# A change to a kernel

A Trainium2 kernel in Tile for eight cores. Each change is traced through the code before it is run; then its result is given, and at the end why.

## The inputs

From the reference program:

~~~python
kernel_name = 'mk_xattn_ffn_d1_seqx_r4_076a68'
~~~

The reference program's inputs, by name, type and shape, before any split over the cores:

~~~text
x: bfloat16 [4, 512, 1024]
ctx_4096: bfloat16 [4, 64, 1024]
L0_xattn_Wq: bfloat16 [1536, 1024]
L0_xattn_Wk: bfloat16 [384, 1024]
L0_xattn_Wv: bfloat16 [384, 1024]
L0_xattn_Wo: bfloat16 [1024, 1536]
L0_ffn_gate_w: bfloat16 [1024, 8]
L0_ffn_up_w: bfloat16 [1024, 2048]
L0_ffn_down_w: bfloat16 [2048, 1024]
L0_ffn_fc1_w: bfloat16 [1024, 512]
L0_ffn_fc2_w: bfloat16 [512, 1024]
L0_ffn_expert_w: bfloat16 [512, 512]
L0_ffn_ln_gamma: bfloat16 [1024]
L0_ffn_ln_beta: bfloat16 [1024]
~~~

## The kernel

This version passes the check below.

~~~python
from concourse import mybir
import concourse.bass as bass
from concourse.masks import make_identity
from concourse.replica_groups import get_cc_xor_peer_info
BF = mybir.dt.bfloat16
F32 = mybir.dt.float32
I32 = mybir.dt.int32
ALU = mybir.AluOpType
AF = mybir.ActivationFunctionType
POOL = mybir.EngineType.Pool
PE, SP = mybir.EngineType.PE, mybir.EngineType.SP
EPS = 1e-5
SCALE = 96.0 ** -0.5
ALL = [list(range(8))]
ARMS = 256
SAFE_LO, SAFE_HI = 1e-30, 1e30
def input_shard_spec():
    return {
        "x": (("core_a", "core_b"), "hbm", None),
        "ctx_4096": (("core_a", "core_b"), "hbm", None),
    }
def route(arm, xor):
    p = get_cc_xor_peer_info(arm.logical, xor, node_id_4=arm.node_id_4)
    return dict(pid=p.peer_pid, routing_id=p.peer_routing_id, dma_engine_mask=p.peer_dma_mask)
def kernel(tc, ins, outs):
    nc = tc.nc
    x, ctx = ins["x"], ins["ctx_4096"]
    Wq, Wk, Wv, Wo = (ins["L0_xattn_" + n] for n in ("Wq", "Wk", "Wv", "Wo"))
    gate_w, up_w, down_w, fc1_w, fc2_w, exp_w, gamma, beta = (
        ins["L0_ffn_" + n]
        for n in ("gate_w", "up_w", "down_w", "fc1_w", "fc2_w", "expert_w", "ln_gamma", "ln_beta")
    )
    out = outs[0]
    with (
        tc.sbuf_pool(name="w", bufs=1) as wp,
        tc.sbuf_pool(name="a", bufs=1) as ap,
        tc.sbuf_pool(name="t", bufs=2) as tp,
        tc.psum_pool(name="psb", bufs=2) as psb,
        tc.psum_pool(name="pss", bufs=4) as pss,
        tc.manual_schedule(engines={PE, SP}),
    ):
        wsrc = wp.tile([128, 512], BF, name="wsrc")
        nc.vector.memset(wsrc[:], 0.0)
        eps = wp.tile([128, 1], F32, name="eps")
        nc.vector.memset(eps[:], EPS)
        warm = pss.tile([128, 512], F32, name="sm")
        for _ in range(11):
            nc.tensor.matmul(warm[:], lhsT=wsrc[:, :128], rhs=wsrc[:], start=True, stop=True)
        wdst = wp.tile([128, 1], F32, name="wdst")
        nc.scalar.activation(wdst[:], eps[:], AF.Sqrt)
        xo = ap.tile([128, 2, 1024], BF, name="xo")
        for t in range(2):
            for n in range(2):
                cs = slice(n * 512, n * 512 + 512)
                (nc.sync if n == 0 else nc.scalar).dma_start(out=xo[:, t, cs], in_=x[0, t * 128 : t * 128 + 128, cs])
        hT = ap.tile([128, 8, 288], BF, name="hT")
        nc.sync.dma_start_transpose(out=hT[:, :, 256:288], in_=ctx[0])
        def load_T(w, rows, name, tag=None, width=None, cuts=()):
            n = w.shape[1] // 128
            full = wp.tile([128, width or n * rows], BF, name=name, tag=tag or name)
            t = full[:, : n * rows].rearrange("p (k r) -> p k r", r=rows)
            wfull[name] = full
            for a, b in zip((0,) + cuts, cuts + (rows,)):
                nc.sync.dma_start_transpose(out=t[:, :, a:b], in_=w[a:b, :])
                marks.append(t[0:1, 0, b - 1 : b])
            return t
        def load_N(w, name, pieces=1, tag=None):
            n = w.shape[0] // 128
            t = wp.tile([128, n, w.shape[1]], BF, name=name, tag=tag or name)
            for i in range(pieces):
                a, b = i * n // pieces, (i + 1) * n // pieces
                nc.sync.dma_start(out=t[:, a:b, :], in_=w[a * 128 : b * 128, :].rearrange("(k p) n -> p k n", p=128))
            return t
        wfull, marks = {}, []
        WkT = load_T(Wk, 384, "WkT")
        WvT = load_T(Wv, 384, "WvT")
        WqT = load_T(Wq, 1536, "WqT", tag="bigA", width=16384, cuts=(384, 768))
        ident = wp.tile([128, 128], BF, name="ident")
        make_identity(nc, ident[:])
        onef = wp.tile([128, 1], F32, name="onef")
        nc.vector.memset(onef[:], 1.0)
        ones = wp.tile([128, 128], BF, name="ones")
        nc.gpsimd.memset(ones[:], 1.0)
        V = nc.vector
        def rsqrt(var, r):
            nc.scalar.activation(r, var, AF.Sqrt, bias=eps[:, 0:1])
            V.reciprocal(r, r)
        def ln_stats(srcs):
            st = tp.tile([128, len(srcs), 6], F32, name="st")
            for i, s in enumerate(srcs):
                V.bn_stats(out=st[:, i, :], in_=s)
            mv = tp.tile([128, 2], F32, name="mv")
            V.bn_aggr(out=mv[:], in_=st[:].rearrange("p a b -> p (a b)"))
            r = tp.tile([128, 1], F32, name="r")
            rsqrt(mv[:, 1:2], r[:])
            return mv, r
        cnt = [0]
        def evac(o, i):
            cnt[0] += 1
            (nc.vector.tensor_copy if cnt[0] % 2 else nc.scalar.copy)(o, i)
        def ln(src):
            mv, r = ln_stats([src[:, :512], src[:, 512:]])
            xn = tp.tile([128, 1024], BF, name="xn")
            V.tensor_scalar(
                out=xn[:], in0=src, scalar1=mv[:, 0:1], scalar2=r[:, 0:1], op0=ALU.subtract, op1=ALU.mult
            )
            return xn
        def tr(xn, dst, cp=evac):
            for g in range(2):
                pt = pss.tile([128, 4, 128], BF, name="sm")
                for j in range(4):
                    nc.tensor.transpose(pt[:, j, :], xn[:, (4 * g + j) * 128 : (4 * g + j + 1) * 128], ident[:])
                cp(dst[:, 4 * g : 4 * g + 4, :], pt[:])
        for t in range(2):
            tr(ln(xo[:, t, :]), hT[:, :, t * 128 : (t + 1) * 128])
        PIECES = [(0, 0, 96, 0, 0), (0, 96, 32, 1, 0), (1, 0, 32, 1, 32), (1, 32, 32, 1, 64), (1, 64, 64, 2, 0),
                  (2, 0, 32, 2, 64), (2, 32, 32, 3, 0), (2, 64, 32, 3, 32), (2, 96, 32, 3, 64)]
        def proj96(WT, base, dst, n, w, dve):
            ps = pss.tile([128, 512], F32, name="sm")
            for k in range(8):
                nc.tensor.matmul(
                    ps[:, :n],
                    lhsT=WT[:, k, base + 128 * w : base + 128 * w + 128],
                    rhs=hT[:, k, 0:n],
                    start=(k == 0),
                    stop=(k == 7),
                )
            for tl, p0, c, h, d0 in PIECES:
                if tl == w:
                    (nc.vector.tensor_copy if h in dve else nc.scalar.copy)(dst[d0 : d0 + c, h, 0:n], ps[p0 : p0 + c, :n])
        kT = ap.tile([96, 4, 288], BF, name="kT")
        kO = ap.tile([96, 4, 288], BF, name="kO")
        vT = ap.tile([128, 2, 4, 97], BF, name="vT")
        vO = ap.tile([128, 2, 4, 97], BF, name="vO")
        vC = ap.tile([128, 4, 97], BF, name="vC")
        for w in range(3):
            proj96(WkT, 0, kT, 288, w, (0, 2))
        nc.gpsimd.memset(vT[:, :, :, 96:97], 1.0)
        nc.gpsimd.memset(vC[:], 0.0)
        for g in range(4):
            lo = 32 * (g % 2)
            nc.gpsimd.memset(vC[lo : lo + 32, g, 96:97], 1.0)
        for t in range(2):
            ps = pss.tile([128, 512], F32, name="sm")
            for k in range(8):
                nc.tensor.matmul(
                    ps[:, :384], lhsT=hT[:, k, t * 128 : (t + 1) * 128], rhs=WvT[:, k, :], start=(k == 0), stop=(k == 7)
                )
            evac(vT[:, t, :, 0:96], ps[:, :384].rearrange("p (h d) -> p h d", d=96))
        ps = pss.tile([128, 512], F32, name="sm")
        for k in range(8):
            for g in range(4):
                nc.tensor.matmul(
                    ps[32 * g : 32 * g + 32, :96],
                    lhsT=hT[:, k, 256:288],
                    rhs=WvT[:, k, 96 * g : 96 * g + 96],
                    start=(k == 0),
                    stop=(k == 7),
                    tile_position=(0, 32 * g),
                )
        for g in range(4):
            lo = 32 * (g % 2)
            evac(vC[lo : lo + 32, g, 0:96], ps[32 * g : 32 * g + 32, :96])
        nc.scalar.activation(wdst[0:96, :], kT[:, 3, 0:1], AF.Exp)
        for m in marks:
            nc.gpsimd.tensor_copy(kO[0:1, 0, 0:1], m[0:1])
        with tc.collective(replica_groups=ALL, shared_outs=[kO[:], vO[:], vC[64:128]], sems=2, alternate_barrier_sems=True) as cc:
            for arm in tc.SwitchCoreId([POOL], n=ARMS):
                r = route(arm, 1)
                n = r["dma_engine_mask"].bit_count()
                cc.remote_dma(kO[:], kT[:], remote_sem=cc.sems[0], **r)
                cc.remote_dma(vC[64:128], vC[0:64], remote_sem=cc.sems[1], **r)
                cc.remote_dma(vO[:], vT[:], remote_sem=cc.sems[1], **r)
                cc.wait_inc(cc.sems[0], n, acquire=[kO[:]])
                cc.wait_inc(cc.sems[1], 2 * n, acquire=[vO[:], vC[64:128]])
        wfull["WoT"] = wp.tile([128, 16384], BF, name="WoT", tag="bigB")
        WoT = wfull["WoT"][:, :12288].rearrange("p (k r) -> p k r", r=1024)
        nc.gpsimd.tensor_copy(WoT[0:1, 0, 0:1], kO[0:1, 0, 0:1])
        nc.gpsimd.tensor_copy(WoT[0:1, 0, 0:1], vO[0:1, 0, 0, 0:1])
        for a in (0, 512):
            nc.sync.dma_start_transpose(out=WoT[:, :, a : a + 512], in_=Wo[a : a + 512, :])
        nc.gpsimd.memset(wfull["WoT"][:, 12288:16384], 0.0)
        up = wp.tile([128, 8, 2048], BF, name="up")
        fc1 = wp.tile([128, 8, 512], BF, name="fc1")
        nc.sync.dma_start(out=fc1[:], in_=fc1_w[:, :].rearrange("(k p) n -> p k n", p=128))
        gw = load_N(gate_w, "gw")
        for i in range(2):
            nc.sync.dma_start(
                out=up[:, 4 * i : 4 * i + 4, :], in_=up_w[512 * i : 512 * i + 512, :].rearrange("(k p) n -> p k n", p=128)
            )
        ex = load_N(exp_w, "ex")
        fc2 = load_N(fc2_w, "fc2")
        gb = wp.tile([128, 2, 1024], BF, name="gb", tag="WvT")
        gam, bet = gb[:, 0, :], gb[:, 1, :]
        gs = {f: ap.tile([128, 1024 // f], BF, name="gs%d" % f) for f in (4,)}
        nc.sync.dma_start(out=gam, in_=gamma[:].unsqueeze(0).to_broadcast([128, 1024]))
        nc.sync.dma_start(out=bet, in_=beta[:].unsqueeze(0).to_broadcast([128, 1024]))
        for f, g in gs.items():
            n, w = 128 // f, 1024 // f
            for j in range(f):
                nc.sync.dma_start(
                    out=g[n * j : n * j + n, :], in_=gamma[w * j : w * j + w].unsqueeze(0).to_broadcast([n, w])
                )
        dn = load_N(down_w, "dn", 2, tag="bigA")
        qT = ap.tile([128, 16, 256], BF, name="qT")[0:96]
        oT = ap.tile([128, 12, 256], BF, name="oT")
        rcs = ap.tile([128, 32], F32, name="rcs")
        P, PT, OB = {}, {}, {}
        def Q(g, w):
            proj96(WqT, 384 * g, qT[:, 4 * g : 4 * g + 4, :], 256, w, ((0, 2), (0, 1, 2), range(4), range(4))[g])
        def S(g, t):
            if t % 2 == 0:
                P[g, t // 2] = tp.tile([128, 2, 1024], BF, name="P", bufs=6)
            src = kT if t < 2 else kO
            ps = psb.tile([128, 2, 512], F32, name="big")
            for j in range(2):
                nc.tensor.matmul(
                    ps[:, j, :],
                    lhsT=src[:, g, (t % 2) * 128 : (t % 2) * 128 + 128],
                    rhs=qT[:, 4 * g + 2 * j : 4 * g + 2 * j + 2, :],
                    start=True,
                    stop=True,
                )
            nc.scalar.activation(P[g, t // 2][:, t % 2, :], ps[:].rearrange("p a b -> p (a b)"), AF.Exp, scale=SCALE)
        def T(g0):
            pt = PT[g0] = PT[g0 + 1] = tp.tile([128, 1024], BF, name="pt")
            ps = psb.tile([128, 2, 512], F32, name="big")
            for j in range(2):
                for i in range(4):
                    g = g0 + i % 2
                    nc.tensor.matmul(
                        ps[32 * i : 32 * i + 32, j, :],
                        lhsT=(kT if i < 2 else kO)[:, g, 256:288],
                        rhs=qT[:, 4 * g + 2 * j : 4 * g + 2 * j + 2, :],
                        start=True,
                        stop=True,
                        tile_position=(0, 32 * i),
                    )
            nc.scalar.activation(pt[:], ps[:].rearrange("p a b -> p (a b)"), AF.Exp, scale=SCALE)
        def AV(g, q):
            ps = pss.tile([128, 512], F32, name="sm")
            for h in range(4):
                c0 = h * 256 + q * 128
                o = ps[:, h * 97 : h * 97 + 97]
                for t in range(4):
                    vv = (vT if t < 2 else vO)[:, t % 2, g, :]
                    nc.tensor.matmul(
                        o, lhsT=P[g, t // 2][:, t % 2, c0 : c0 + 128], rhs=vv, start=(t == 0), stop=False
                    )
                nc.tensor.matmul(o, lhsT=PT[g][:, c0 : c0 + 128], rhs=vC[:, g, :], start=False, stop=True)
            pv = ps[:, 0:388].rearrange("p (h d) -> p h d", d=97)
            rc = rcs[:, 8 * g + 4 * q : 8 * g + 4 * q + 4].unsqueeze(2)
            nc.vector.reciprocal(rc, pv[:, :, 96:97])
            ob = OB[g, q] = tp.tile([128, 384], BF, name="ob", bufs=3)
            nc.vector.tensor_tensor(
                out=ob[:].rearrange("p (h d) -> p h d", d=96),
                in0=pv[:, :, 0:96],
                in1=rc.to_broadcast([128, 4, 96]),
                op=ALU.mult,
            )
        def OT(g, q):
            pt2 = pss.tile([128, 3, 128], BF, name="sm")
            for j in range(3):
                nc.tensor.transpose(pt2[:, j, :], OB[g, q][:, 128 * j : 128 * j + 128], ident[:])
            V.tensor_copy(oT[:, 3 * g : 3 * g + 3, q * 128 : q * 128 + 128], pt2[:])
        Q(0, 0), Q(0, 1), Q(0, 2)
        Q(1, 0), Q(1, 1), S(0, 0), Q(1, 2), S(0, 1)
        Q(2, 0), Q(2, 1), S(1, 0), Q(2, 2), S(1, 1), Q(3, 0)
        T(0), S(0, 2), Q(3, 1), S(0, 3), Q(3, 2), S(1, 2), AV(0, 0), S(1, 3), AV(0, 1), OT(0, 0)
        S(2, 0), OT(0, 1), AV(1, 0), S(2, 1), S(2, 2), AV(1, 1), S(2, 3), OT(1, 0), T(2), OT(1, 1)
        S(3, 0), AV(2, 0), S(3, 1), AV(2, 1), S(3, 2), OT(2, 0), S(3, 3), OT(2, 1)
        okm = ap.tile([128, 2, 32], F32, name="okm")
        bad = ap.tile([1, 1], I32, name="bad")
        def guard():
            V.tensor_scalar(out=okm[:, 0, :], in0=rcs[:], scalar1=SAFE_LO, scalar2=None, op0=ALU.is_gt)
            V.scalar_tensor_tensor(
                out=okm[:, 1, :], in0=rcs[:], scalar=SAFE_HI, in1=okm[:, 0, :], op0=ALU.is_lt, op1=ALU.mult
            )
        def guard_sum():
            ps = pss.tile([128, 512], F32, name="sm")
            nc.tensor.matmul(ps[0:1, 0:32], lhsT=onef[:], rhs=okm[:, 1, :], start=True, stop=True)
            n = tp.tile([1, 1], F32, name="nok")
            V.tensor_reduce(out=n[:], in_=ps[0:1, 0:32], axis=mybir.AxisListType.X, op=ALU.add)
            V.tensor_scalar(out=bad[:], in0=n[:], scalar1=4095.5, scalar2=None, op0=ALU.is_lt)
        def flat(t):
            return t.rearrange("p a b -> p (a b)")
        def exact_attention():
            qf, kf, of = flat(qT[:]), flat(kT[:]), flat(kO[:])
            vf = [t.rearrange("p a b -> p (a b)") for t in (vT[:, 0], vT[:, 1], vC[:], vO[:, 0], vO[:, 1])]
            o4 = oT[:].rearrange("p (g j) c -> p g j c", j=3)
            with tc.For_i(0, 4, 2) as g0, tc.For_i(0, 256, 128) as q0:
                obs = [tp.tile([128, 384], BF, name="ob", bufs=3) for _ in range(2)]
                with tc.For_i(0, 4, 1) as h:
                    for par in range(2):
                        g = g0 + par
                        ps = [pss.tile([128, 512], F32, name="sm") for _ in range(2)]
                        ql = qf[:, bass.ds(g * 1024 + q0 + h * 256, 128)]
                        nc.tensor.matmul(ps[0][:, :288], lhsT=ql, rhs=kf[:, bass.ds(g * 288, 288)], start=True, stop=True)
                        nc.tensor.matmul(ps[1][:, :288], lhsT=ql, rhs=of[:, bass.ds(g * 288, 288)], start=True, stop=True)
                        mx = tp.tile([128, 3], F32, name="mx")
                        V.tensor_reduce(out=mx[:, 0:1], in_=ps[0][:, :288], axis=mybir.AxisListType.X, op=ALU.max)
                        V.tensor_reduce(out=mx[:, 1:2], in_=ps[1][:, :288], axis=mybir.AxisListType.X, op=ALU.max)
                        V.tensor_tensor(out=mx[:, 2:3], in0=mx[:, 0:1], in1=mx[:, 1:2], op=ALU.max)
                        V.tensor_scalar(out=mx[:, 2:3], in0=mx[:, 2:3], scalar1=-SCALE, scalar2=None, op0=ALU.mult)
                        pf = tp.tile([128, 2048], BF, name="pf", tag="P", bufs=6)
                        p, pT = pf[:, 0:640], pf[:, 640:1280].rearrange("p (t q) -> p t q", t=5)
                        c = 256 + 32 * par
                        V.memset(p[:, 256:384], 0.0)
                        for o, i in (
                            (p[:, 0:256], ps[0][:, :256]),
                            (p[:, c : c + 32], ps[0][:, 256:288]),
                            (p[:, c + 64 : c + 96], ps[1][:, 256:288]),
                            (p[:, 384:640], ps[1][:, :256]),
                        ):
                            nc.scalar.activation(o, i, AF.Exp, bias=mx[:, 2:3], scale=SCALE)
                        for t0, n in ((0, 3), (3, 2)):
                            pt = pss.tile([128, 4, 128], BF, name="sm")
                            for t in range(n):
                                nc.tensor.transpose(pt[:, t, :], p[:, (t0 + t) * 128 : (t0 + t + 1) * 128], ident[:])
                            V.tensor_copy(pT[:, t0 : t0 + n, :], pt[:, 0:n, :])
                        po = pss.tile([128, 512], F32, name="sm")
                        for t, v in enumerate(vf):
                            nc.tensor.matmul(
                                po[:, :97], lhsT=pT[:, t, :], rhs=v[:, bass.ds(g * 97, 97)], start=(t == 0), stop=(t == 4)
                            )
                        rc = tp.tile([128, 1], F32, name="rc1")
                        V.reciprocal(rc[:], po[:, 96:97])
                        V.tensor_scalar(
                            out=obs[par][:, bass.ds(h * 96, 96)],
                            in0=po[:, 0:96],
                            scalar1=rc[:, 0:1],
                            scalar2=None,
                            op0=ALU.mult,
                        )
                for par in range(2):
                    pt2 = pss.tile([128, 3, 128], BF, name="sm")
                    for j in range(3):
                        nc.tensor.transpose(pt2[:, j, :], obs[par][:, 128 * j : 128 * j + 128], ident[:])
                    V.tensor_copy(o4[:, bass.ds(g0 + par, 1), :, bass.ds(q0, 128)], pt2[:].unsqueeze(1))
        x1 = [tp.tile([128, 1024], F32, name="x1", tag="P", bufs=6) for _ in range(2)]
        nT = ap.tile([128, 8, 256], BF, name="nT", tag="hT")
        rwb = ap.tile([128, 256], F32, name="rwb")
        xn2 = [None, None]
        def wo(q, ps, n, cs):
            for c in cs:
                nc.tensor.matmul(
                    ps,
                    lhsT=oT[:, c, q * 128 : q * 128 + 128],
                    rhs=WoT[:, c, n * 512 : n * 512 + 512],
                    start=(c == 0),
                    stop=(c == 11),
                )
        st2 = [tp.tile([128, 2, 6], F32, name="st2") for _ in range(2)]
        def add_x(q, ps, n):
            cs = slice(n * 512, n * 512 + 512)
            V.tensor_tensor(out=x1[q][:, cs], in0=ps, in1=xo[:, q, cs], op=ALU.add)
            V.bn_stats(out=st2[q][:, n, :], in_=x1[q][:, cs])
        def ln2(q):
            mv = tp.tile([128, 2], F32, name="mv")
            V.bn_aggr(out=mv[:], in_=st2[q][:].rearrange("p a b -> p (a b)"))
            r = tp.tile([128, 1], F32, name="r")
            rsqrt(mv[:, 1:2], r[:])
            xn2[q] = tp.tile([128, 1024], BF, name="xn")
            V.tensor_scalar(
                out=xn2[q][:], in0=x1[q][:], scalar1=mv[:, 0:1], scalar2=r[:, 0:1], op0=ALU.subtract, op1=ALU.mult
            )
        def bank():
            return psb.tile([128, 2, 512], F32, name="big")[:, 0, :]
        pw = [bank(), bank()]
        wo(0, pw[0], 0, range(6))
        AV(3, 0), AV(3, 1)
        guard()
        wo(0, pw[0], 0, range(6, 9))
        wo(0, pw[1], 1, range(3))
        OT(3, 0)
        guard_sum()
        wo(0, pw[1], 1, range(3, 6))
        wo(0, pw[0], 0, range(9, 12))
        OT(3, 1)
        wo(0, pw[1], 1, range(6, 12))
        flag = nc.values_load(bad[:], min_val=0, max_val=1)
        with tc.If(flag == 1):
            exact_attention()
            for n in range(2):
                wo(0, pw[n], n, range(1))
            with tc.For_i(1, 11, 1) as c:
                for n in range(2):
                    nc.tensor.matmul(
                        pw[n],
                        lhsT=flat(oT[:])[:, bass.ds(c * 256, 128)],
                        rhs=flat(WoT)[:, bass.ds(c * 1024 + n * 512, 512)],
                        start=False,
                        stop=False,
                    )
            for n in range(2):
                wo(0, pw[n], n, range(11, 12))
        for n in range(2):
            add_x(0, pw[n], n)
        ln2(0)
        pw = [pss.tile([128, 512], F32, name="sm")[:] for _ in range(2)]
        for c in range(0, 9, 3):
            for n in range(2):
                wo(1, pw[n], n, range(c, c + 3))
        tr(xn2[0], nT[:, :, 0:128])
        for n in range(2):
            wo(1, pw[n], n, range(9, 12))
        for n in range(2):
            add_x(1, pw[n], n)
        ln2(1)
        ev = wfull["WoT"]
        GROUPS = [(0, 1), (128, 4), (160, 4), (192, 4), (224, 4)]
        sizes = [8192 // f for _, f in GROUPS]
        evs = [
            ev[:, sum(sizes[:i]) : sum(sizes[: i + 1])].rearrange("p (s c) -> p s c", s=8) for i in range(5)
        ]
        xe = wp.tile([128, 2, 4, 256], BF, name="xe", tag="WkT")
        xl, eo = xe[:, 0], xe[:, 1]
        xbc = ap.tile([128, 2048], BF, name="xbc", tag="qT")
        res = [xbc[:, sum(sizes[:i]) // 8 : sum(sizes[: i + 1]) // 8] for i in range(5)]
        pms, msk = {}, {}
        for f in (4,):
            n = 128 // f
            pms[f] = ap.tile([128, 128], F32, name="pm%d" % f)
            msk[f] = ap.tile([128, f, 6], F32, name="msk%d" % f)
            nc.gpsimd.memset(msk[f][:], 0.0)
            for i in range(f):
                nc.gpsimd.memset(msk[f][n * i : n * i + n, i, :], 1.0)
                for j in range(f):
                    nc.gpsimd.tensor_copy(
                        pms[f][n * i : n * i + n, n * j : n * j + n], ident[n * i : n * i + n, n * i : n * i + n]
                    )
        def residual(i):
            r0, f = GROUPS[i]
            n, w, t, p = 128 // f, 1024 // f, r0 // 128, r0 % 128
            for j in range(f):
                nc.gpsimd.tensor_tensor(
                    out=res[i][n * j : n * j + n, :],
                    in0=x1[t][p : p + n, w * j : w * j + w],
                    in1=bet[p : p + n, w * j : w * j + w],
                    op=ALU.add,
                )
        def gate(q):
            rows = slice(q * 128, q * 128 + 128)
            ps = pss.tile([128, 512], F32, name="sm")
            for k in range(8):
                nc.tensor.matmul(ps[:, :8], lhsT=nT[:, k, rows], rhs=gw[:, k, :], start=(k == 0), stop=(k == 7))
            m8 = tp.tile([128, 8], F32, name="m8")
            V.max(out=m8[:], in_=ps[:, :8])
            rw = tp.tile([128, 1], F32, name="rw")
            V.tensor_tensor(out=rw[:], in0=m8[:, 0:1], in1=m8[:, 1:2], op=ALU.add)
            dg = tp.tile([128, 2, 128], BF, name="dg")
            V.tensor_scalar(out=dg[:, 0, :], in0=ident[:], scalar1=rw[:, 0:1], scalar2=None, op0=ALU.mult)
            V.scalar_tensor_tensor(
                out=dg[:, 1, :], in0=ident[:], scalar=rw[:, 0:1], in1=dg[:, 0, :], op0=ALU.mult, op1=ALU.subtract
            )
            return dg
        def lat1(q):
            rows = slice(q * 128, q * 128 + 128)
            ps = pss.tile([128, 4, 128], F32, name="sm")
            for m in range(4):
                for k in range(8):
                    nc.tensor.matmul(
                        ps[:, m, :],
                        lhsT=fc1[:, k, m * 128 : m * 128 + 128],
                        rhs=nT[:, k, rows],
                        start=(k == 0),
                        stop=(k == 7),
                    )
            nc.scalar.copy(xl[:, :, rows], ps[:])
        def lat2(q, dg):
            rows = slice(q * 128, q * 128 + 128)
            ps2 = pss.tile([128, 512], F32, name="sm")
            for j in range(2):
                nc.tensor.matmul(ps2[:, :128], lhsT=ones[:], rhs=dg[:, j, :], start=(j == 0), stop=(j == 1))
            nc.scalar.copy(rwb[:, rows], ps2[:, :128])
            ps = pss.tile([128, 4, 128], F32, name="sm")
            for m in range(4):
                for k in range(4):
                    nc.tensor.matmul(
                        ps[:, m, :],
                        lhsT=ex[:, k, m * 128 : m * 128 + 128],
                        rhs=xl[:, k, rows],
                        start=(k == 0),
                        stop=(k == 3),
                    )
            V.tensor_tensor(
                out=eo[:, :, rows],
                in0=ps[:],
                in1=rwb[:, rows].unsqueeze(1).to_broadcast([128, 4, 128]),
                op=ALU.mult,
            )
        def upj(q, h, i4):
            rows = slice(q * 128, q * 128 + 128)
            ps = pss.tile([128, 4, 128], F32, name="sm")
            for i in range(4):
                for k in range(8):
                    nc.tensor.matmul(
                        ps[:, i, :],
                        lhsT=up[:, k, (4 * i4 + i) * 128 : (4 * i4 + i + 1) * 128],
                        rhs=nT[:, k, rows],
                        start=(k == 0),
                        stop=(k == 7),
                    )
            r = tp.tile([128, 4, 128], BF, name="relu")
            nc.scalar.activation(r[:], ps[:], AF.Relu)
            V.tensor_tensor(out=h[:, 4 * i4 : 4 * i4 + 4, :], in0=r[:], in1=r[:], op=ALU.mult)
        def out_rows(i, hook=None):
            r0, f = GROUPS[i]
            n, w, t, p = 128 // f, 1024 // f, r0 // 128, r0 % 128
            halves = 2 if f == 1 else 1
            w2 = 512 if f == 1 else w
            st = tp.tile([128, 2, 6], F32, name="st")
            pp = []
            for b in range(halves):
                ps = pss.tile([128, 512], F32, name="sm")
                for m in range(20):
                    if m == 10 and hook:
                        hook()
                    l, wt = (eo[:, m, r0 : r0 + n], fc2[:, m, :]) if m < 4 else (h[t][:, m - 4, p : p + n], dn[:, m - 4, :])
                    for j in range(f):
                        nc.tensor.matmul(
                            ps[n * j : n * j + n, :w2],
                            lhsT=l,
                            rhs=wt[:, (b + j) * w2 : (b + j + 1) * w2],
                            start=(m == 0),
                            stop=(m == 19),
                            **({"tile_position": (0, n * j)} if f == 4 else {}),
                        )
                V.bn_stats(out=st[:, b, :], in_=ps[:, :w2])
                pp.append(ps)
            return st, pp, w2
        def finish(i, st, pp, w2):
            f = GROUPS[i][1]
            mv = tp.tile([128, 2], F32, name="mv")
            if f == 1:
                gm = gam
                V.bn_aggr(out=mv[:], in_=st[:].rearrange("p a b -> p (a b)"))
            else:
                gm = gs[f]
                sm = tp.tile([128, f, 6], F32, name="sm%d" % f)
                V.tensor_tensor(out=sm[:], in0=msk[f][:], in1=st[:, 0:1, :].to_broadcast([128, f, 6]), op=ALU.mult)
                pc = pss.tile([128, 512], F32, name="sm")
                nc.tensor.matmul(
                    pc[:, 0 : 6 * f], lhsT=pms[f][:], rhs=sm[:].rearrange("p a b -> p (a b)"), start=True, stop=True
                )
                V.bn_aggr(out=mv[:], in_=pc[:, 0 : 6 * f])
            mean, var = mv[:, 0:1], mv[:, 1:2]
            r = tp.tile([128, 1], F32, name="r")
            t1 = []
            for b, ps in enumerate(pp):
                z = tp.tile([128, 512], BF, name="z")
                V.scalar_tensor_tensor(
                    out=z[:, :w2], in0=ps[:, :w2], scalar=mean, in1=gm[:, b * w2 : b * w2 + w2], op0=ALU.subtract, op1=ALU.mult
                )
                t1.append(z)
            rsqrt(var, r[:])
            for b, z in enumerate(t1):
                cs = slice(b * w2, b * w2 + w2)
                V.scalar_tensor_tensor(
                    out=evs[i][:, 0, cs], in0=z[:, :w2], scalar=r[:, 0:1], in1=res[i][:, cs], op0=ALU.mult, op1=ALU.add
                )
        def send(cc):
            for arm in tc.SwitchCoreId([POOL], n=ARMS):
                rank = arm.logical % 8
                if rank:
                    for i, view in enumerate(evs):
                        cc.remote_dma(view[:, rank, :], view[:, 0, :], remote_sem=cc.sems[i], **route(arm, rank))
        def receive(cc, i):
            for arm in tc.SwitchCoreId([POOL], n=ARMS):
                if arm.logical % 8 == 0:
                    if i == 0:
                        cc.wait_entry_barrier(synchronizes=[ev[:]])
                    total = sum(route(arm, s)["dma_engine_mask"].bit_count() for s in range(1, 8))
                    cc.wait_inc(cc.sems[i], total, acquire=[evs[i][:, 1:8, :]])
        dst = out[:, :, :].rearrange("b (hh r) c -> r (b hh) c", hh=2)
        def store(i):
            r0, f = GROUPS[i]
            n, w = 128 // f, 1024 // f
            for j in range(f):
                nc.sync.dma_start(out=dst[r0 : r0 + n, :, w * j : w * j + w], in_=evs[i][n * j : n * j + n])
        h = [tp.tile([128, 16, 128], BF, name="h", tag="P", bufs=6) for _ in range(2)]
        residual(0)
        for i in range(1, 5):
            residual(i)
        with tc.collective(replica_groups=ALL, shared_outs=[ev[:]], sems=5, alternate_barrier_sems=True) as cc:
            dg = gate(0)
            lat1(0), upj(0, h[0], 0), upj(0, h[0], 1)
            tr(xn2[1], nT[:, :, 128:256])
            lat2(0, dg)
            upj(0, h[0], 2), upj(0, h[0], 3)
            dg = gate(1)
            lat1(1)
            y = out_rows(0)
            upj(1, h[1], 0)
            finish(0, *y)
            receive(cc, 0), store(0)
            lat2(1, dg)
            for i4 in range(1, 4):
                upj(1, h[1], i4)
            def close(i):
                finish(i, *y[i])
                receive(cc, i), store(i)
            y = {1: out_rows(1)}
            for i in range(2, 5):
                y[i] = out_rows(i, lambda: close(i - 1))
            close(4)
            send(cc)
~~~

## The check

Each version is built for the chip and then run in the instruction-level simulator with its race detector on. The run must end, and the outputs must be finite and agree with the reference within bounds. A version can fail by a data race, a semaphore race, a deadlock, NaN or inf, wrong values, a read of memory that it has not written, or a refusal by the build. The simulator fills memory that was never written with NaN and refuses most reads of bytes that still belong to an earlier tile. Tile gives a tile its slot at its first write; tiles of one tag take their slots in the order in which the code first writes them, while other ready work may be reordered; a deadlock over slots is found when the kernel is built.

## Change 1, to the kernel above

~~~diff
--- before.py
+++ after.py
@@ -267,7 +267,7 @@
         Q(1, 0), Q(1, 1), S(0, 0), Q(1, 2), S(0, 1)
         Q(2, 0), Q(2, 1), S(1, 0), Q(2, 2), S(1, 1), Q(3, 0)
         T(0), S(0, 2), Q(3, 1), S(0, 3), Q(3, 2), S(1, 2), AV(0, 0), S(1, 3), AV(0, 1), OT(0, 0)
-        S(2, 0), OT(0, 1), AV(1, 0), S(2, 1), S(2, 2), AV(1, 1), S(2, 3), OT(1, 0), T(2), OT(1, 1)
+        S(2, 0), AV(1, 0), OT(0, 1), S(2, 1), S(2, 2), AV(1, 1), S(2, 3), OT(1, 0), T(2), OT(1, 1)
         S(3, 0), AV(2, 0), S(3, 1), AV(2, 1), S(3, 2), OT(2, 0), S(3, 3), OT(2, 1)
         okm = ap.tile([128, 2, 32], F32, name="okm")
         bad = ap.tile([1, 1], I32, name="bad")
@@ -366,7 +366,7 @@
             )
         def bank():
             return psb.tile([128, 2, 512], F32, name="big")[:, 0, :]
-        pw = [bank(), bank()]
+        pw = [pss.tile([128, 512], F32, name="sm")[:] for _ in range(2)]
         wo(0, pw[0], 0, range(6))
         AV(3, 0), AV(3, 1)
         guard()
@@ -397,7 +397,7 @@
         for n in range(2):
             add_x(0, pw[n], n)
         ln2(0)
-        pw = [pss.tile([128, 512], F32, name="sm")[:] for _ in range(2)]
+        pw = [bank(), bank()]
         for c in range(0, 9, 3):
             for n in range(2):
                 wo(1, pw[n], n, range(c, c + 3))
~~~

### Trace

1. Hunks, in order.
 - Hunk 1 swaps `OT(0, 1)` and `AV(1, 0)` in PE order. It touches tag `sm` (4 one-bank slots), tag `ob` (3 slots), and `oT`.
 - Hunk 2 takes the q=0 `pw` pair from `pss` tag `sm` instead of `psb` tag `big` (2 two-bank slots). The pair lives until `add_x(0, ...)`, across the `If`.
 - Hunk 3 takes the q=1 `pw` pair from `bank()`, so from `big`.

2. Hunk 1, inputs. `AV(1, 0)` reads `P[1,0]`, `P[1,1]`, `PT[1]`, `vT`, `vO` and `vC`. `S(1, 3)` was issued on the previous line and `T(0)` sets `PT[1]`, so every writer precedes it. `OT(0, 1)` reads `OB[0,1]` from `AV(0, 1)`, also earlier. No name is read before it is set.

3. Hunk 1, `ob` slots. First writes run (0,0), (0,1), (1,0), (1,1), (2,0), (2,1), (3,0), (3,1).
 - The third, (1,0), uses the third slot, with `OT(0, 1)` still to come.
 - The fourth, (1,1), needs (0,0), freed by `OT(0, 0)` a line above.
 - (2,0) needs (0,1), freed by `OT(0, 1)`, which still precedes `AV(1, 1)`.
 - (2,1) needs (1,0), freed by `OT(1, 0)`; (3,0) needs `OT(1, 1)`; (3,1) needs `OT(2, 0)`. All come earlier in PE order, so there is no cycle.

4. Hunk 1, `sm` slots. An AV bank is freed by the reciprocal and `tensor_tensor` on VectorE, an OT bank by `V.tensor_copy`. Neither waits on later PE work beyond the `ob` releases just walked. Tag `P` keeps its order: `P[3,0]` needs `P[0,0]`, last read in `AV(0, 1)`; `P[3,1]` needs a second slot, and `AV(1, 1)` precedes `S(3, 2)`.

5. Hunk 2, before the `If`. Do four `sm` slots suffice with two held? First writes are pw0 at `wo(0, pw[0], 0, range(6))`, then AV(3,0), AV(3,1), pw1 at `wo(0, pw[1], 1, range(3))`, OT(3,0), guard sum, OT(3,1). At pw1 the worst case is pw0, two AV banks and pw1: exactly four. OT(3,0) then needs the AV(3,0) bank, freed by the VectorE ops that it depends on anyway. The guard sum takes the AV(3,1) bank, freed by its own VectorE reads. OT(3,1) takes whatever OT(3,0) or the guard frees. The fifth tile would meet pw0 if slots went round strictly in turn, but allocation is from the pool of free slots, so a still-held pw0 is passed over.

6. Hunk 2, inside `exact_attention()`. pw0 and pw1 stay live, since `add_x` reads them after the `If`, so two slots remain.
 - First trip, par 0: `ps[0]` and `ps[1]` take both. The maxima and the four `AF.Exp` activations are their last readers.
 - The first `pt` transposes need `p`, written by those activations, and take a freed bank; the second `pt` takes the other. `po` needs the first `pt` freed by `V.tensor_copy(pT...)`, which it depends on for `pT`.
 - par 1: its two `ps` need the second `pt` and `po`, freed by a copy, and by `V.reciprocal` and the `tensor_scalar` into `obs`.
 - Middle and last trips repeat this. The two `pt2` after the h loop need one slot each.
 The peak is four, and PE order keeps par 1's `ps` behind par 0's `po`. The loop fits with no spare.

7. Could an open sum in pw be damaged by another `start=True`? The Trainium skill says a first matmul clears bits over its own 2 KiB bank and written quadrants. An fp32 `[128, 512]` tile fills one bank, and live tiles have different banks. After the fallback, `wo(0, pw[n], n, range(1))` restarts each sum with `start=True`, and the loop plus `range(11, 12)` continue it. The sum is correct either way.

8. Hunk 2, operands. `pw[n]` is a 2-D `[128, 512]` AP, the same shape as `[:, 0, :]` gave. `add_x` has one PSUM input and `xo` in SBUF, which is legal for VectorE.

9. Hunk 3. `bank()` is still defined. The last `big` tiles are `S(3, 2)` and `S(3, 3)`, freed by their exps, which AV(3, *) needed. Both `big` slots are therefore free, and nothing later asks for `big`. Only column block 0 is written and read; block 1 is never read. Meanwhile `tr(xn2[0], ...)` uses `sm`, whose pw slots are freed by `add_x(0, ...)`, and those precede the normalisation it reads. PSUM stays at 4 + 4 = 8 banks.

10. Weighing. No new memory is shared without Tile's tracking, and arithmetic is unchanged. The riskiest place is the `sm` count inside `exact_attention()`, where two held and two needed make four. It is closed by the activations that free `ps` before `pt` is written. A remaining doubt is how the builder treats outer live slots of a tag used in a dynamic loop. The forecast is a pass.

Verdict before the run: it passes the check (chance of passing: 86 in 100).

### Result

The version deadlocked.

~~~text
concourse.bass_interp.DeadlockException: Deadlock detected!
Tile sm_2187 (needed by I-2149, BassTileLoopBlock from kernel.py::291) is waiting for a slot of tag 'sm' (without tag= or offset=, a tile's tag is its name) of pool 'pss' (bufs=4); only 2 of that tag's slots are held (by sm_2043, sm_2044), but this control-flow block can't start until as many are free as its body uses.
If the tiles on a line above must be live at the same time, raise bufs= for their tag or give some of them another tag.
Core 0 deadlocked waiting for tile slot sm_2187 (space=PSUM, bytes=262144, tag=Some("sm_pss_107")) in instruction I-2149
Core 0, ins I-2263, InstMatmult from kernel.py::346 deadlocked waiting for instruction I-2257, InstTensorCopy from kernel.py::339 to complete in instruction I-2263
Core 0, ins I-2263, InstMatmult from kernel.py::346 deadlocked waiting for instruction I-2149, BassTileLoopBlock from kernel.py::291 to start in instruction I-2263
Core 0, ins I-2264, InstMatmult from kernel.py::346 deadlocked waiting for instruction I-2257, InstTensorCopy from kernel.py::339 to complete in instruction I-2264
Core 0, ins I-2264, InstMatmult from kernel.py::346 deadlocked waiting for instruction I-2263, InstMatmult from kernel.py::346 to start in instruction I-2264
Core 0, ins I-2265, BassTileLoopBlock from kernel.py::386 deadlocked waiting for instruction I-2257, InstTensorCopy from kernel.py::339 to complete in instruction I-2265
Core 0, ins I-2265, BassTileLoopBlock from kernel.py::386 deadlocked waiting for instruction I-2262, InstTensorCopy from kernel.py::339 to complete in instruction I-2265
Core 0, ins I-2265, BassTileLoopBlock from kernel.py::386 deadlocked waiting for instruction I-2176, BassTileBranchHintPlaceholder from kernel.py::293 to start in instruction I-2265
Core 0, ins I-2265, BassTileLoopBlock from kernel.py::386 deadlocked waiting for instruction I-2165, BassTileBranchHintPlaceholder from kernel.py::291 to start in instruction I-2265
[cut]
~~~

## Trying a fix

The message names the outer loop of exact_attention(), kernel.py::291, wanting slot sm_2187 of tag 'sm' (bufs=4). Two slots are held by sm_2043 and sm_2044, which are the pw pair that change 1 moved into pss; the other two are free. The block starts only when as many are free as its body uses, so the body uses more than two, whatever its own releases would allow later. pw is released by add_x(0, ...), after the If, so neither side can move. The rest of the message is cut. A repair has to give the body's PSUM tiles slots that pw does not hold. Tag 'big' has both slots free between S(3, 3) and the q=1 pair, and PSUM has no bank left for more slots.

~~~diff
--- before.py
+++ after.py
@@ -294,5 +294,5 @@
                     for par in range(2):
                         g = g0 + par
-                        ps = [pss.tile([128, 512], F32, name="sm") for _ in range(2)]
+                        ps = [psb.tile([128, 512], F32, name="big") for _ in range(2)]
                         ql = qf[:, bass.ds(g * 1024 + q0 + h * 256, 128)]
                         nc.tensor.matmul(ps[0][:, :288], lhsT=ql, rhs=kf[:, bass.ds(g * 288, 288)], start=True, stop=True)
@@ -315,9 +315,9 @@
                             nc.scalar.activation(o, i, AF.Exp, bias=mx[:, 2:3], scale=SCALE)
                         for t0, n in ((0, 3), (3, 2)):
-                            pt = pss.tile([128, 4, 128], BF, name="sm")
+                            pt = psb.tile([128, 4, 128], BF, name="big")
                             for t in range(n):
                                 nc.tensor.transpose(pt[:, t, :], p[:, (t0 + t) * 128 : (t0 + t + 1) * 128], ident[:])
                             V.tensor_copy(pT[:, t0 : t0 + n, :], pt[:, 0:n, :])
-                        po = pss.tile([128, 512], F32, name="sm")
+                        po = psb.tile([128, 512], F32, name="big")
                         for t, v in enumerate(vf):
                             nc.tensor.matmul(
@@ -334,5 +334,5 @@
                         )
                 for par in range(2):
-                    pt2 = pss.tile([128, 3, 128], BF, name="sm")
+                    pt2 = psb.tile([128, 3, 128], BF, name="big")
                     for j in range(3):
                         nc.tensor.transpose(pt2[:, j, :], obs[par][:, 128 * j : 128 * j + 128], ident[:])
~~~

The fallback then asks for no sm slot, and the body can use at most the two big slots, both free at its start. Inside, the exps free both ps tiles before pt, the copies free the pt tiles for po and the next ps, and po is freed by its VectorE reads. The new risk is that exactly two slots serve two live ps tiles with no spare. PSUM stays at eight banks. A pass is likely. Chance of passing: 88 in 100.

The patched version passed the check.

The run confirms that the loop in `exact_attention()` starts and completes scheduling once its four PSUM allocations use `big`, and that two slots serve its body. The patched version was not run on a chip. It cures the fault for the check and keeps every hunk of the change. In the fallback, the body's PSUM tiles now share two slots instead of four.

## Why change 1 failed

The deciding rule is in the message: where, as here, the held slots of a tag belong to tiles that the block's body does not use, a control-flow block starts only when as many slots of that tag are free as its body uses. Two slots of `sm` were free and the block still waited, so the builder counted more than two for the body, although the patched version shows that two slots can serve the same tiles. Reuse inside the body cannot begin while the block waits. Before the change, `pw` sat in `big`, a tag that this body never wrote, so all of `sm` could be free at the start of the loop.

On a chip. The build stops while the instructions are being ordered, so no program exists and nothing reaches a chip.

The trace in hindsight. Step 6 went wrong: "The peak is four, and PE order keeps par 1's `ps` behind par 0's `po`. The loop fits with no spare." It let the slots inside the loop be handed out tile by tile, as in straight-line code, beside the two that `pw` holds.

The printed code showed the exposure. The body writes ten `sm` tiles per h trip and two `pt2` after the h loop, under a tag of four slots, while two more tiles of that tag stay live across the whole block. Step 10 named exactly this doubt, "how the builder treats outer live slots of a tag used in a dynamic loop", and then forecast a pass. Its ground, that the count is "closed by the activations that free `ps` before `pt` is written", falls with step 6, since those activations lie inside the block that cannot start.

The patched version shows where step 6's reasoning does apply: the same body recycles its tiles through two slots of `big`, both of which are free when the block starts.

Step 5's count before the `If` and the `ob` and `P` orders of steps 3 and 4 hold on recount.

To carry over. When a change keeps a tile live across an `If` or `For_i` block, check whether the block's body writes tiles of the same tag. By the message's rule, where the held slots of the tag belong to tiles that the body does not use, as many slots as the builder counts for the body must be free when the block starts, and that count can be above the least number that a tile-by-tile walk of the body finds.
